# A change to a kernel

A Trainium2 kernel in raw Bass. Each change is traced through the code before it is run; then its result is given, and at the end why.

## The inputs

From the reference program:

~~~python
kernel_name = 'mk_macaron_d1_jaxref_r8_edc369'
_drawn_inputs = setup_inputs
def setup_inputs(seed: int=0):
    np.random.seed(seed)
    _w = jnp.asarray
    def _L0_attn_setup():
        import jax, jax.numpy as jnp
        import numpy as np
        D_MODEL = 128
        NUM_HEADS = 16
        B, S = (1, 512)
        key = jax.random.key(seed)
        kx, kq, kk, kv, ko = jax.random.split(key, 5)
        std = (1.0 / D_MODEL) ** 0.5
        def trunc(k):
            return std * jax.random.truncated_normal(k, -3.0, 3.0, (D_MODEL, D_MODEL), dtype=jnp.float32)
        return {'x': jax.random.normal(kx, (B, S, D_MODEL), dtype=jnp.float32), 'W_Q': trunc(kq), 'W_K': trunc(kk), 'W_V': trunc(kv), 'W_O': trunc(ko)}
    _L0_attn_in = _L0_attn_setup()
    def _L0_ffn_setup():
        import jax, jax.numpy as jnp
        import numpy as np
        NUM_EXPERTS = 8
        TOP_K = 2
        def _swiglu(x, w1, w2, w3):
            return jax.nn.silu(x @ w1) * (x @ w3) @ w2
        key = jax.random.key(seed)
        ks = jax.random.split(key, 9)
        B, S, D, H, E = (1, 128, 128, 128, NUM_EXPERTS)
        std = 0.02
        return {'x': jax.random.normal(ks[0], (B, S, D), jnp.float32), 'router_w': jax.random.normal(ks[1], (D, E), jnp.float32) * std, 'expert_bias': jnp.zeros((E,), jnp.float32), 'w1': jax.random.normal(ks[2], (E, D, H), jnp.float32) * std, 'w2': jax.random.normal(ks[3], (E, H, D), jnp.float32) * std, 'w3': jax.random.normal(ks[4], (E, D, H), jnp.float32) * std, 'sw1': jax.random.normal(ks[5], (D, H), jnp.float32) * std, 'sw2': jax.random.normal(ks[6], (H, D), jnp.float32) * std, 'sw3': jax.random.normal(ks[7], (D, H), jnp.float32) * std}
    _L0_ffn_in = _L0_ffn_setup()
    _d = {'L0_attn_x': _L0_attn_in['x'], 'L0_attn_W_Q': _L0_attn_in['W_Q'], 'L0_attn_W_K': _L0_attn_in['W_K'], 'L0_attn_W_V': _L0_attn_in['W_V'], 'L0_attn_W_O': _L0_attn_in['W_O'], 'L0_ffn_router_w': _L0_ffn_in['router_w'], 'L0_ffn_expert_bias': _L0_ffn_in['expert_bias'], 'L0_ffn_w1': _L0_ffn_in['w1'], 'L0_ffn_w2': _L0_ffn_in['w2'], 'L0_ffn_w3': _L0_ffn_in['w3'], 'L0_ffn_sw1': _L0_ffn_in['sw1'], 'L0_ffn_sw2': _L0_ffn_in['sw2'], 'L0_ffn_sw3': _L0_ffn_in['sw3']}
    _x0 = _d['L0_attn_x']
    _d['L0_attn_x'] = jax.random.normal(jax.random.fold_in(jax.random.key(seed), 1), (32, 256, 128), dtype=_x0.dtype)
    del _x0
    return _d
def setup_inputs(seed=0):
    import zlib
    import numpy as np
    out = dict(_drawn_inputs(seed))
    spreads = {'L0_ffn_expert_bias': (0.0, 0.8)}
    factors = {'L0_ffn_router_w': 8.0,
     'L0_ffn_w1': 8.0,
     'L0_ffn_w2': 8.0,
     'L0_ffn_w3': 8.0,
     'L0_ffn_sw1': 8.0,
     'L0_ffn_sw2': 8.0,
     'L0_ffn_sw3': 8.0}
    for name, (base, spread) in spreads.items():
        noise = np.random.default_rng([zlib.crc32(name.encode()), seed]).standard_normal(out[name].shape)
        drawn = base * np.exp(spread * noise) if base else spread * noise
        out[name] = jnp.asarray(drawn.astype(out[name].dtype))
    for name, factor in factors.items():
        out[name] = (out[name] * factor).astype(out[name].dtype)
    return out
~~~

## The kernel

This version passes the check below. Parts that the changes do not touch are left out, as marked.

~~~python
from contextlib import ExitStack
import concourse.bass as bass
from concourse import mybir
ALU = mybir.AluOpType
ACT = mybir.ActivationFunctionType
AX = mybir.AxisListType
F32 = mybir.dt.float32
F16 = mybir.dt.float16
BF16 = mybir.dt.bfloat16
P = 128
SEQ = 256
TILES = 4
CHUNK = TILES * P
CHUNKS = 32 * SEQ // CHUNK
EXPERTS = 8
STEPS = EXPERTS + 1
LAG = 3
LN_EPS = 1e-5
HEADS = 16
HEAD = P // HEADS
GROUPS = 4
ROWS = P // GROUPS
MAX_ROW = 3 * HEAD
SCALE = float(HEAD) ** -0.5
UNITS = 4
FAR = 1e30
GATE_PARTS = (0, 2, 7, 12, 17, 20)
GATE_STEPS = GATE_PARTS[-1]
DMA = 16
def run_pairs(eng, chunk):
    chunk(0, 0)
    chunk(1, 1)
    with eng.Fori(1, CHUNKS // 2 - 1) as pair:
        chunk(pair * 2, 0)
        chunk(pair * 2 + 1, 1)
    chunk(CHUNKS - 2, 0)
    chunk(CHUNKS - 1, 1)
def is_first(c):
    return isinstance(c, int) and c == 0
def is_last(c):
    return isinstance(c, int) and c == CHUNKS - 1
def exists(c):
    return not isinstance(c, int) or 0 <= c < CHUNKS
def wait_count(eng, sem, value):
    if not isinstance(value, int) or value > 0:
        eng.wait_ge(sem, value)
LN_STEPS = 2 * TILES
def norm_stats(dve, nc, c, x, buf, step, scaled):
    base = c * LN_STEPS
    wait_count(dve, scaled, c)
    for t in range(TILES):
        nc.vector.bn_stats(buf["stats"][:, t, :], x[:, c * TILES + t, :]).then_inc(step, 1)
    dve.wait_ge(step, base + TILES)
    nc.vector.memset(buf["spare"][:, :], 0.0)
    for t in range(TILES):
        nc.vector.bn_aggr(buf["moments"][:, t, :], buf["stats"][:, t, :]).then_inc(step, 1)
def norm_root(pool, nc, c, buf, step, rooted):
    pool.wait_ge(step, (c + 1) * LN_STEPS)
    nc.gpsimd.tensor_tensor(buf["var_eps"][:, :], buf["moments"][:, :, 1], buf["eps"][:, :], ALU.add).then_inc(rooted, 1)
    pool.wait_ge(rooted, 2 * c + 1)
    nc.gpsimd.tensor_tensor(buf["rstd"][:, :], buf["var_eps"][:, :], buf["power"][:, :], ALU.pow).then_inc(rooted, 1)
def norm_scale(dve, nc, c, x, buf, rooted, scaled):
    dve.wait_ge(rooted, 2 * c + 2)
    for t in range(TILES):
        last = nc.vector.tensor_scalar(buf["xn"][:, t, :], x[:, c * TILES + t, :], buf["moments"][:, t, 0:1],
                                       buf["rstd"][:, t:t + 1], ALU.subtract, ALU.mult)
    last.then_inc(scaled, 1)
def ffn_phase(nc, x, consts, w, phase, x_dram, out):
    with ExitStack() as ctx:
        def sb(name, shape, dt):
            return ctx.enter_context(nc.sbuf_tensor(f"{name}_{phase}", shape, dt))
        def bank(name):
            return ctx.enter_context(nc.psum_tensor(f"{name}_{phase}", [P, CHUNK], F32))
        def sem(name):
            return ctx.enter_context(nc.semaphore(f"{name}_{phase}"))
# ... lines 76 to 129 left out
            def norm(c, slot):
                if x_dram is not None:
                    dve.wait_ge(x_loaded[slot], ((c - slot) // 2 + 1) * DMA if isinstance(c, int)
                                else (c - slot) * (DMA // 2) + DMA)
                norm_stats(dve, nc, c, x, buf, ln_step, ln_done)
            def scale(c):
                wait_count(dve, xt_done, c)
                norm_scale(dve, nc, c, x, buf, ln_rooted, ln_done)
            def split_x(c, slot):
                dve.wait_ge(xhi_done, c + 1)
                nc.vector.tensor_tensor(xt_lo[slot][:, :], t_bank[:, :], xt_hi[slot][:, :],
                                        ALU.subtract).then_inc(xlo_done, 1)
# ... lines 142 to 146 left out
                def then(ins):
                    done[0] += 1
                    ins.then_inc(gate_step, 1)
                    if done[0] < last:
                        dve.wait_ge(gate_step, c * GATE_STEPS + done[0])
                def wide(v):
                    return v[:, :].unsqueeze(2).to_broadcast([P, TILES, EXPERTS])
# ... lines 154 to 210 left out
            def residual(c):
                dve.wait_ge(y_tok_done, c + 1)
                nc.vector.tensor_tensor(x[:, bass.ds(c * TILES, TILES), :], x[:, bass.ds(c * TILES, TILES), :],
                                        t_bank[:, :].rearrange("p (t d) -> p t d", d=P), ALU.add).then_inc(x_added, 1)
# ... lines 215 to 237 left out
        def _(pe):
            def turn_x(c):
                pe.wait_ge(ln_done, c + 1)
                wait_count(pe, x_added, c - 2)
                for t in range(TILES):
                    last = nc.tensor.transpose(t_bank[:, t * P:(t + 1) * P], xn[:, t, :], ident[:, :])
                last.then_inc(xt_done, 1)
            def router(c, slot):
                pe.wait_ge(xhi_done, c + 1)
                pe.wait_ge(xlo_done, c + 1)
                wait_count(pe, gate_t_done, c)
                for t in range(TILES):
                    tile = slice(t * P, (t + 1) * P)
                    pairs = ((xt_hi, w["router_hi"]), (xt_hi, w["router_lo"]), (xt_lo, w["router_hi"]))
                    for i, (xs, ws) in enumerate(pairs):
                        last = nc.tensor.matmul(logits[:, t, :], xs[slot][:, tile], ws[:, :],
                                                start=(i == 0), stop=(i == 2))
                last.then_inc(logits_done, 1)
            def turn_gates(c):
                pe.wait_ge(gates_done, c + 1)
                for t in range(TILES):
                    last = nc.tensor.transpose(gate_tp[:, t * P:(t + 1) * P], gate_parts[:, t, :],
                                               consts["ident16"][:, :])
                last.then_inc(gate_tp_done, 1)
            def up(c, slot, e):
                n, k = c * STEPS + e, (slot + e) % 2
                if e == 0:
                    pe.wait_ge(xhi_done, c + 1)
                    pe.wait_ge(xlo_done, c + 1)
                for dst, name, free, done in ((a_bank, "w1", silu_done, a_done), (b_bank, "w3", prod_done, b_done)):
                    wait_count(pe, free, n - 1)
                    pairs = ((w[name + "_hi"], xt_hi), (w[name + "_lo"], xt_hi), (w[name + "_hi"], xt_lo))
                    for i, (ws, xs) in enumerate(pairs):
                        last = nc.tensor.matmul(dst[k][:, :], ws[:, e, :], xs[slot][:, :], start=(i == 0), stop=(i == 2))
                    last.then_inc(done, 1)
            def spread_gate(c, slot, e):
                if e == 1:
                    pe.wait_ge(gate_t_done, c + 1)
                wait_count(pe, h_done, c * EXPERTS + e - 1)
                nc.tensor.matmul(gate_bank[:, :], select_gate[:, e - 1, :], gate_t[slot][:, :],
                                 start=True, stop=True).then_inc(gate_b_done, 1)
            def down(c, slot, e):
                n, k = c * STEPS + e, e % 3
                pe.wait_ge(hhi_done, n + 1)
                pe.wait_ge(hlo_done, n + 1)
                if e == 0:
                    wait_count(pe, yt_done, c)
                pairs = ((w["w2_hi"], h_hi), (w["w2_lo"], h_hi), (w["w2_hi"], h_lo))
                for i, (ws, hs) in enumerate(pairs):
                    last = nc.tensor.matmul(y_bank[:, :], ws[:, e, :], hs[k][:, :],
                                            start=(e == 0 and i == 0), stop=(e == STEPS - 1 and i == 2))
                last.then_inc(w2_done, 1)
            def turn_y(c):
                pe.wait_ge(yt_done, c + 1)
                pe.wait_ge(xlo_done, min(c + 2, CHUNKS) if isinstance(c, int) else c + 2)
                for t in range(TILES):
                    last = nc.tensor.transpose(t_bank[:, t * P:(t + 1) * P], yt[:, t * P:(t + 1) * P], ident[:, :])
                last.then_inc(y_tok_done, 1)
            def chunk(c, slot):
                for e in range(STEPS):
                    up(c, slot, e)
                    if e > 0:
                        spread_gate(c, slot, e)
                    if e == 0 and not is_last(c):
                        turn_x(c + 1)
                    if e >= LAG:
                        down(c, slot, e - LAG)
                    elif not is_first(c):
                        down(c - 1, 1 - slot, STEPS - LAG + e)
                    if e == 1 and not is_last(c):
                        router(c + 1, 1 - slot)
                    if e == 4 and not is_first(c):
                        turn_y(c - 1)
                    if e == 7 and not is_last(c):
                        turn_gates(c + 1)
            turn_x(0)
# ... lines 314 to 320 left out
        def _(act):
            def split_x(c, slot):
                act.wait_ge(xt_done, c + 1)
                wait_count(act, b_done, (c - 1) * STEPS)
                nc.scalar.activation(xt_hi[slot][:, :], t_bank[:, :], ACT.Copy).then_inc(xhi_done, 1)
            def expd(c):
                act.wait_ge(gate_step, c * GATE_STEPS + GATE_PARTS[1])
                nc.scalar.activation(g["expd"][:, :, :], g["shifted"][:, :, :], ACT.Exp).then_inc(expd_done, 1)
            def take_gates(c, slot):
                act.wait_ge(gate_tp_done, c + 1)
                wait_count(act, gate_b_done, (c - 1) * EXPERTS)
                nc.scalar.activation(gate_t[slot][:, :], gate_tp, ACT.Copy).then_inc(gate_t_done, 1)
            def silu_a(c, slot, e):
                n, k = c * STEPS + e, (slot + e) % 2
                act.wait_ge(a_done, n + 1)
                wait_count(act, prod_done, n - 1)
                nc.scalar.activation(silu[k][:, :], a_bank[k][:, :], ACT.Silu).then_inc(silu_done, 1)
            def split_h(c, slot, e):
                n, k = c * STEPS + e, e % 3
                if e == 0:
                    act.wait_ge(prod_done, n + 1)
                else:
                    act.wait_ge(h_done, c * EXPERTS + e)
                wait_count(act, w2_done, n - 2)
                wait_count(act, hlo_done, n - 2)
                nc.scalar.activation(h_hi[k][:, :], h[k][:, :], ACT.Copy).then_inc(hhi_done, 1)
            def take_y(c):
                act.wait_ge(w2_done, (c + 1) * STEPS)
                wait_count(act, y_tok_done, c)
                nc.scalar.activation(yt[:, :], y_bank[:, :], ACT.Copy, scale=0.5).then_inc(yt_done, 1)
            def chunk(c, slot):
                for e in range(STEPS):
                    silu_a(c, slot, e)
                    if e == 0 and not is_last(c):
                        split_x(c + 1, 1 - slot)
                    if e > 0:
                        split_h(c, slot, e - 1)
                    elif not is_first(c):
                        split_h(c - 1, 1 - slot, STEPS - 1)
                    if e == 3 and not is_first(c):
                        take_y(c - 1)
                    if e == 3 and not is_last(c):
                        expd(c + 1)
                    if e == 8 and not is_last(c):
                        take_gates(c + 1, 1 - slot)
            split_x(0, 0)
# ... lines 367 to 372 left out
        def _(pool):
            def low_part(c, e):
                n, k = c * STEPS + e, e % 3
                pool.wait_ge(hhi_done, n + 1)
                wait_count(pool, w2_done, n - 2)
                nc.gpsimd.tensor_tensor(h_lo[k][:, :], h[k][:, :], h_hi[k][:, :], ALU.subtract).then_inc(hlo_done, 1)
            def chunk(c, slot):
                for e in range(STEPS):
                    low_part(c, e)
                    if e == 5 and exists(c + 2):
                        norm_root(pool, nc, c + 2, buf, ln_step, ln_rooted)
            norm_root(pool, nc, 0, buf, ln_step, ln_rooted)
            norm_root(pool, nc, 1, buf, ln_step, ln_rooted)
            run_pairs(pool, chunk)
def split_weights(nc, consts, w, ffn, attn, bias, router):
    with ExitStack() as ctx:
        def sb(name, shape, dt):
            return ctx.enter_context(nc.sbuf_tensor(name, shape, dt))
        def sem(name):
            return ctx.enter_context(nc.semaphore(name))
# ... lines 393 to 395 left out
        turned_bank = ctx.enter_context(nc.psum_tensor("turned_bank", [P, 4 * P], F32))
# ... lines 397 to 403 left out
        def _(sp):
            for n in names:
                shared, routed = ffn[n]
                sp.dma_start(raw[n][:, 0, :], shared).then_inc(loaded, DMA)
                sp.dma_start(raw[n][:, 1:STEPS, :], routed.rearrange("e d h -> d e h")).then_inc(loaded, DMA)
            sp.dma_start(raw_router[:, :], router).then_inc(loaded, DMA)
            sp.dma_start(consts["bias"][:, :], bias.rearrange("(a e) -> a e", a=1).to_broadcast([P, EXPERTS])
                         ).then_inc(loaded, DMA)
            for n in attn:
                sp.dma_start(raw_attn[n][:, :], attn[n]).then_inc(loaded, DMA)
            sp.wait_ge(loaded, loads * DMA)
        @block.gpsimd
        def _(pool):
            nc.gpsimd.memset(zeros[:, :], 0.0).then_inc(zeroed, 1)
            pool.wait_ge(zeroed, 1)
            nc.gpsimd.affine_select(out=consts["ident"][:, :], in_=zeros[:, :], compare_op=ALU.not_equal, fill=1.0,
                                    base=0, pattern=[[-1, P]], channel_multiplier=1).then_inc(ident_done, 1)
            nc.gpsimd.affine_select(out=consts["causal"][:, :], in_=zeros[:, :], compare_op=ALU.is_ge, fill=-FAR,
                                    base=0, pattern=[[-1, P]], channel_multiplier=1).then_inc(tables, 1)
            nc.gpsimd.memset(consts["eps"][:, :], LN_EPS).then_inc(tables, 1)
            nc.gpsimd.memset(consts["power"][:, :], -0.5).then_inc(tables, 1)
            for e in range(EXPERTS):
                nc.gpsimd.memset(consts["order"][:, e:e + 1], float(EXPERTS - e)).then_inc(tables, 1)
        @block.tensor
        def _(pe):
            pe.wait_ge(loaded, loads * DMA)
            pe.wait_ge(ident_done, 1)
            for i, n in enumerate(attn):
                last = nc.tensor.transpose(turned_bank[:, i * P:(i + 1) * P], raw_attn[n][:, :], consts["ident"][:, :])
            last.then_inc(turned, 1)
        @block.scalar
        def _(act):
            act.wait_ge(loaded, loads * DMA)
            for n in names:
                nc.scalar.activation(w[n + "_hi"][:, :, :], raw[n][:, :, :], ACT.Copy).then_inc(hi_done, 1)
            nc.scalar.activation(w["router_hi"][:, :], raw_router[:, :], ACT.Copy).then_inc(hi_done, 1)
            act.wait_ge(turned, 1)
            nc.scalar.activation(w["attn_hi"][:, :, :], turned_bank[:, :].rearrange("p (i n) -> p i n", n=P),
                                 ACT.Copy).then_inc(hi_done, 1)
        @block.vector
        def _(dve):
            dve.wait_ge(ident_done, 1)
            ident = consts["ident"]
            nc.vector.tensor_copy(consts["ident16"][:, :], ident[:, :]).then_inc(tables, 1)
            nc.vector.tensor_copy(consts["ident_b"][:, :], ident[:, :]).then_inc(tables, 1)
            K = 2 * EXPERTS
# ... lines 450 to 461 left out
            nc.vector.tensor_tensor(w["attn_lo"][:, :, :], turned_bank[:, :].rearrange("p (i n) -> p i n", n=P),
                                    w["attn_hi"][:, :, :], ALU.subtract).then_inc(lo_done, 1)
            select_heads(nc, consts, tables)
def select_heads(nc, consts, tables):
    ident = consts["ident"][:, :].rearrange("p (g j d) -> p g j d", g=GROUPS, j=UNITS)
    for name, places in (("sel_q_hi", (0, 1)), ("sel_q_lo", (2,)), ("sel_k_hi", (0, 2)), ("sel_k_lo", (1,))):
        table = consts[name][:, :, :].rearrange("p g (j r) -> p g j r", r=ROWS)
        for place in range(ROWS // HEAD):
            dst = table[:, :, :, place * HEAD:(place + 1) * HEAD]
            if place in places:
                nc.vector.tensor_copy(dst, ident).then_inc(tables, 1)
            else:
                nc.vector.tensor_scalar(dst, ident, 0.0, None, ALU.mult).then_inc(tables, 1)
    nc.vector.tensor_reduce(consts["max_row"][:, :], consts["ident"][:, MAX_ROW:P:ROWS], AX.X,
                            ALU.add).then_inc(tables, 1)
JOBS = ["q", "k", "o10", "o11", "Q00", "K00", "y1", "Q01", "K01", "z1", "m10", "m11",
        "Q10", "K10", "o00", "o01", "Q11", "K11", "y0", "v", "z0", "x", "m00", "m01"]
SHIFT = {n: -2 if n == "x" else -1 if n in ("m00", "m01") or n[0] in "qkQKv" else 1 if n in ("o10", "o11", "y1", "z1")
         else 0 for n in JOBS}
def jobs_of(turn):
    return [n for n in JOBS if exists(turn - SHIFT[n])]
def job_at(c, name):
    if isinstance(c, int):
        turn = c + SHIFT[name]
        n = sum(len(jobs_of(t)) for t in range(-2, turn)) + jobs_of(turn).index(name)
        return n % 2, n // 2
    n = sum(len(jobs_of(t)) for t in range(-2, 1)) + (SHIFT[name] - 1) * len(JOBS) + JOBS.index(name)
    return n % 2, c * (len(JOBS) // 2) + n // 2
JOBS_BEHIND = ((("q", "k"), ("o10", "o11", "Q00", "K00"), ("y1", "Q01", "K01"), ("z1",)),
               (("Q10", "K10"), ("o00", "o01", "Q11", "K11"), ("y0", "v"), ("z0", "x")))
def attention_phase(nc, x, consts, w):
    with ExitStack() as ctx:
        def sb(name, shape, dt):
            return ctx.enter_context(nc.sbuf_tensor(f"{name}_at", shape, dt))
        def bank(name):
            return ctx.enter_context(nc.psum_tensor(f"{name}_at", [P, CHUNK], F32))
        def sem(name):
            return ctx.enter_context(nc.semaphore(f"{name}_at"))
        ident, ident16 = consts["ident"], consts["ident16"]
        buf = {
            "stats": sb("stats", [P, TILES, 6], F32), "moments": sb("moments", [P, TILES, 2], F32),
            "rstd": sb("rstd", [P, TILES], F32), "var_eps": sb("var_eps", [P, TILES], F32), "power": consts["power"],
            "eps": consts["eps"], "spare": sb("spare", [P, 1], F32),
            "xn": sb("xn", [P, TILES, P], F32),
        }
        xn = buf["xn"]
        xt_hi, xt_lo = sb("xt_hi", [P, CHUNK], F16), sb("xt_lo", [P, CHUNK], F16)
        part = {n: sb(n, [P, CHUNK], F16) for n in ("q_hi", "q_lo", "k_hi", "k_lo")}
        q_pack = [sb(f"q_pack{s}", [P, GROUPS, CHUNK], F16) for s in range(2)]
        k_pack = [sb(f"k_pack{s}", [P, GROUPS, CHUNK], F16) for s in range(2)]
        v_ones = [sb(f"v_ones{s}", [P, TILES, HEADS, ROWS], F32) for s in range(2)]
        neg_max = sb("neg_max", [P, 2, GROUPS, UNITS, ROWS], F16)
        probs = [sb(f"probs{s}", [P, 3, CHUNK], F32) for s in range(2)]
        o_t = [sb(f"o_t{s}", [P, UNITS, SEQ], F32) for s in range(2)]
        inv = sb("inv", [P, 2, UNITS, GROUPS], F32)
        y = sb("y", [P, 2, P], F32)
        yt_hi, yt_lo = sb("yt_hi", [P, SEQ], F16), sb("yt_lo", [P, SEQ], F16)
        score_bank = [bank(f"score{s}") for s in range(2)]
        prob_bank = [bank(f"prob{i}") for i in range(3)]
        o_bank = bank("o")
        job_bank = [bank(f"job{s}") for s in range(2)]
        job_written = [sem(f"job_written{s}") for s in range(2)]
        job_taken = [sem(f"job_taken{s}") for s in range(2)]
        ln_step, ln_rooted, ln_done, buffers_set = (sem(n) for n in ("ln_step", "ln_rooted", "ln_done", "buffers_set"))
        xhi_done, qkhi_done, yhi_done, inv_done = (sem(n) for n in ("xhi_done", "qkhi_done", "yhi_done", "inv_done"))
        mask_begun = sem("mask_begun")
        scored, max_done = sem("scored"), sem("max_done")
        st_done, exp_done, masked, pv_done, o_done = (
            sem(n) for n in ("st_done", "exp_done", "masked", "pv_done", "o_done"))
        block = ctx.enter_context(nc.Block())
        def take(eng, c, name):
            k, before = job_at(c, name)
            eng.wait_ge(job_written[k], before + 1)
            return job_bank[k], job_taken[k]
        def wait_taken(eng, c, name):
            k, before = job_at(c, name)
            eng.wait_ge(job_taken[k], before + 1)
        def packed(pack, name):
            b, half = int(name[1]), int(name[2])
            return pack[:, 2 * half:2 * half + 2, b * SEQ:(b + 1) * SEQ]
        def unit_rows(j):
            return slice(ROWS * j, ROWS * (j + 1))
        def turn_jobs(do, c, slot, names):
            for name in names:
                if exists(c - SHIFT[name]):
                    do(c - SHIFT[name], (slot - SHIFT[name]) % 2, name)
        @block.tensor
        def _(pe):
            def begin(c, name):
                k, before = job_at(c, name)
                wait_count(pe, job_taken[k], before)
                return job_bank[k], job_written[k]
            def product(dst, pairs):
                for n, (stationary, moving) in enumerate(pairs):
                    last = nc.tensor.matmul(dst, stationary, moving, start=(n == 0), stop=(n == 2))
                return last
            w_hi, w_lo = w["attn_hi"], w["attn_lo"]
            def job(c, slot, name):
                kind = name[0]
                if kind == "x":
                    pe.wait_ge(ln_done, c + 1)
                    dst, done = begin(c, name)
                    for t in range(TILES):
                        last = nc.tensor.transpose(dst[:, t * P:(t + 1) * P], xn[:, t, :], ident[:, :])
                elif kind in "qk":
                    wait_taken(pe, c, "x")
                    dst, done = begin(c, name)
                    i = "qk".index(kind)
                    last = product(dst[:, :], ((w_hi[:, i, :], xt_hi[:, :]), (w_lo[:, i, :], xt_hi[:, :]),
                                               (w_hi[:, i, :], xt_lo[:, :])))
                elif kind in "QK":
                    m, b, half = kind.lower(), int(name[1]), int(name[2])
                    wait_taken(pe, c, m)
                    dst, done = begin(c, name)
                    tokens = slice(b * SEQ, (b + 1) * SEQ)
                    for i in range(2):
                        tile = dst[:, i * SEQ:(i + 1) * SEQ]
                        nc.tensor.matmul(tile, consts[f"sel_{m}_hi"][:, 2 * half + i, :], part[m + "_hi"][:, tokens],
                                         start=True, stop=False)
                        last = nc.tensor.matmul(tile, consts[f"sel_{m}_lo"][:, 2 * half + i, :],
                                                part[m + "_lo"][:, tokens], start=False, stop=True)
                elif kind == "v":
                    dst, done = begin(c, name)
                    for t in range(TILES):
                        tile = slice(t * P, (t + 1) * P)
                        last = product(dst[:, tile], ((xt_hi[:, tile], w_hi[:, 2, :]), (xt_hi[:, tile], w_lo[:, 2, :]),
                                                      (xt_lo[:, tile], w_hi[:, 2, :])))
                elif kind == "o":
                    b, t = int(name[1]), int(name[2])
                    pe.wait_ge(o_done, c * 2 * UNITS + (b + 1) * UNITS)
                    dst, done = begin(c, name)
                    for j in range(UNITS):
                        last = nc.tensor.transpose(dst[:, j * P:(j + 1) * P], o_t[b][:, j, t * P:(t + 1) * P],
                                                   ident[:, :])
                elif kind == "y":
                    b = int(name[1])
                    wait_taken(pe, c, f"o{b}0")
                    wait_taken(pe, c, f"o{b}1")
                    dst, done = begin(c, name)
                    for t in range(2):
                        last = nc.tensor.transpose(dst[:, t * P:(t + 1) * P], y[:, t, :], ident[:, :])
                elif kind == "z":
                    wait_taken(pe, c, "y" + name[1])
                    dst, done = begin(c, name)
                    for t in range(2):
                        tile = slice(t * P, (t + 1) * P)
                        last = product(dst[:, tile], ((yt_hi[:, tile], w_hi[:, 3, :]), (yt_hi[:, tile], w_lo[:, 3, :]),
                                                      (yt_lo[:, tile], w_hi[:, 3, :])))
                elif kind == "m":
                    b, t = int(name[1]), int(name[2])
                    pe.wait_ge(max_done, c * 24 + (b + 1) * 12)
                    dst, done = begin(c, name)
                    for g in range(GROUPS):
                        last = nc.tensor.matmul(dst[:, g * P:(g + 1) * P],
                                                neg_max[:, t, g, :, :].rearrange("p j r -> p (j r)"), ident16[:, :],
                                                start=True, stop=True)
                last.then_inc(done, 1)
            def scores(c, slot, b, j):
                if j == 0:
                    wait_taken(pe, c, f"Q{b}1")
                    wait_taken(pe, c, f"K{b}1")
                rows, first = unit_rows(j), b * SEQ
                for i in range(3):
                    n = c * 24 + b * 12 + 3 * j + i
                    wait_count(pe, max_done, n - 1)
                    dst = score_bank[(3 * j + i) % 2]
                    groups = range(GROUPS) if i == 0 else range(2 * i - 2, 2 * i)
                    keys = P if i == 0 else SEQ
                    view = dst[:, :].rearrange("p (h k) -> p h k", k=keys)
                    nc.tensor.matmul(view[:, :, keys - P:keys], consts["ident_b"][:, :],
                                     consts["causal"][:, :].unsqueeze(1).to_broadcast([P, len(groups), P]),
                                     start=True, stop=False, skip_group_check=True)
                    q0 = first + (0 if i == 0 else P)
                    for h, g in enumerate(groups):
                        last = nc.tensor.matmul(view[:, h, :], q_pack[slot][rows, g, q0:q0 + P],
                                                k_pack[slot][rows, g, first:first + keys], start=False,
                                                stop=(h == len(groups) - 1), skip_group_check=True)
                    last.then_inc(scored, 1)
            def scores_t(c, slot, b, j):
                rows, first = unit_rows(j), b * SEQ
                unit = c * 2 * UNITS + b * UNITS + j
                if j == 0:
                    wait_taken(pe, c, f"m{b}0")
                    wait_taken(pe, c, f"m{b}1")
                for i in range(3):
                    wait_count(pe, exp_done, unit * 3 - 2 + i)
                    pe.wait_ge(buffers_set, 1)
                    keys = slice(first, first + P) if i < 2 else slice(first + P, first + SEQ)
                    queries = slice(keys.start, first + SEQ)
                    width = queries.stop - queries.start
                    for h, g in enumerate(range(2 * i, 2 * i + 2) if i < 2 else range(GROUPS)):
                        last = nc.tensor.matmul(prob_bank[i][:, h * width:(h + 1) * width],
                                                k_pack[slot][rows, g, keys], q_pack[slot][rows, g, queries],
                                                start=True, stop=True)
                    last.then_inc(st_done, 1)
            def weigh(c, slot, b, j):
                unit = c * 2 * UNITS + b * UNITS + j
                if j == 0 and b == 0:
                    wait_taken(pe, c, "v")
                pe.wait_ge(masked, unit * 2 + 2)
                wait_count(pe, o_done, unit)
                for t in range(2):
                    for g in range(GROUPS):
                        src = (probs[j % 2][:, g // 2, (g % 2) * SEQ:(g % 2 + 1) * SEQ] if t == 0
                               else probs[j % 2][:, 2, g * P:(g + 1) * P])
                        last = nc.tensor.matmul(o_bank[g * ROWS:(g + 1) * ROWS, t * P:SEQ],
                                                v_ones[slot][:, 2 * b + t, GROUPS * g + j, :], src,
                                                start=(t == 0), stop=(t == 1), skip_group_check=True)
                last.then_inc(pv_done, 1)
            def turn(c, slot):
                for b in range(2):
                    for j in range(UNITS):
                        scores_t(c, slot, b, j)
                        if b == 0:
                            scores(c, slot, 1, j)
                        elif exists(c + 1):
                            scores(c + 1, 1 - slot, 0, j)
                        if j > 0:
                            weigh(c, slot, b, j - 1)
                        elif b == 1:
                            weigh(c, slot, 0, UNITS - 1)
                        elif exists(c - 1):
                            weigh(c - 1, 1 - slot, 1, UNITS - 1)
                        turn_jobs(job, c, slot, JOBS_BEHIND[b][j])
                    turn_jobs(job, c, slot, ("m10", "m11") if b == 0 else ("m00", "m01"))
            turn_jobs(job, -2, 0, ("x",))
            turn_jobs(job, -1, 1, JOBS[:-3])
            turn_jobs(job, -1, 1, ("x",))
            for j in range(UNITS):
                scores(0, 0, 0, j)
            turn_jobs(job, -1, 1, ("m00", "m01"))
            run_pairs(pe, turn)
            weigh(CHUNKS - 1, 1, 1, UNITS - 1)
            turn_jobs(job, CHUNKS, 0, JOBS)
        @block.vector
        def _(dve):
            def norm(c):
                norm_stats(dve, nc, c, x, buf, ln_step, ln_done)
            def scale(c):
                if not is_first(c):
                    wait_taken(dve, c - 1, "x")
                norm_scale(dve, nc, c, x, buf, ln_rooted, ln_done)
            def job(c, slot, name):
                kind = name[0]
                if kind in "Kv":
                    return
                src, done = take(dve, c, name)
                if kind == "x":
                    dve.wait_ge(xhi_done, c + 1)
                    last = nc.vector.tensor_tensor(xt_lo[:, :], src[:, :], xt_hi[:, :], ALU.subtract)
                elif kind in "qk":
                    dve.wait_ge(qkhi_done, c * 2 + (1 if kind == "q" else 2))
                    last = nc.vector.tensor_tensor(part[kind + "_lo"][:, :], src[:, :], part[kind + "_hi"][:, :],
                                                   ALU.subtract)
                elif kind == "Q":
                    wait_count(dve, st_done, (c - 1) * 6 * UNITS)
                    last = nc.vector.tensor_copy(packed(q_pack[slot], name),
                                                 src[:, :].rearrange("p (g n) -> p g n", n=SEQ))
                elif kind == "m":
                    first = int(name[1]) * SEQ + int(name[2]) * P
                    q = q_pack[slot][:, :, first:first + P]
                    last = nc.vector.tensor_tensor(q, src[:, :].rearrange("p (g q) -> p g q", q=P), q, ALU.add)
                elif kind == "o":
                    b, t = int(name[1]), int(name[2])
                    o = src[:, :].rearrange("p (j g r) -> p j g r", j=UNITS, r=ROWS)
                    nc.vector.reciprocal(inv[:, t, :, :], o[:, :, :, HEAD]).then_inc(inv_done, 1)
                    dve.wait_ge(inv_done, c * 4 + 2 * b + t + 1)
                    last = nc.vector.tensor_tensor(y[:, t, :].rearrange("p (g j d) -> p j g d", j=UNITS, d=HEAD),
                                                   o[:, :, :, 0:HEAD],
                                                   inv[:, t, :, :].unsqueeze(3).to_broadcast([P, UNITS, GROUPS, HEAD]),
                                                   ALU.mult)
                elif kind == "y":
                    dve.wait_ge(yhi_done, c * 2 + int(name[1]) + 1)
                    last = nc.vector.tensor_tensor(yt_lo[:, :], src[:, 0:SEQ], yt_hi[:, :], ALU.subtract)
                elif kind == "z":
                    rows = x[:, bass.ds(c * TILES + 2 * int(name[1]), 2), :]
                    last = nc.vector.tensor_tensor(rows, rows, src[:, 0:SEQ].rearrange("p (t d) -> p t d", d=P),
                                                   ALU.add)
                last.then_inc(done, 1)
            def maxima(c, b, j):
                for i in range(3):
                    n = c * 24 + b * 12 + 3 * j + i
                    dve.wait_ge(scored, n + 1)
                    src = score_bank[(3 * j + i) % 2][:, :].rearrange("p (h k) -> p h k", k=P if i == 0 else SEQ)
                    dst = (neg_max[:, 0, :, j, MAX_ROW] if i == 0 else neg_max[:, 1, 2 * i - 2:2 * i, j, MAX_ROW])
                    nc.vector.tensor_reduce(dst, src, AX.X, ALU.max, negate=True).then_inc(max_done, 1)
            def turn(c, slot):
                for b in range(2):
                    for j in range(UNITS):
                        if b == 0:
                            maxima(c, 1, j)
                        elif exists(c + 1):
                            maxima(c + 1, 0, j)
                        if b == 1 and j == 1 and exists(c + 2):
                            norm(c + 2)
                        if b == 1 and j == 2 and exists(c + 2):
                            scale(c + 2)
                        turn_jobs(job, c, slot, JOBS_BEHIND[b][j])
                    turn_jobs(job, c, slot, ("m10", "m11") if b == 0 else ("m00", "m01"))
            nc.vector.memset(neg_max[:, :, :, :, :].rearrange("p a b c d -> p (a b c d)"), 0.0)
            for s in range(2):
                v = v_ones[s][:, :, :, :].rearrange("p t h r -> p (t h) r")
                nc.vector.memset(v[:, :, HEAD + 1:ROWS], 0.0)
                last = nc.vector.memset(v[:, :, HEAD:HEAD + 1], 1.0)
            last.then_inc(buffers_set, 1)
            norm(0)
            scale(0)
            turn_jobs(job, -2, 0, ("x",))
            turn_jobs(job, -1, 1, JOBS[:-3])
            norm(1)
            scale(1)
            turn_jobs(job, -1, 1, ("x",))
            dve.wait_ge(buffers_set, 1)
            for j in range(UNITS):
                maxima(0, 0, j)
            turn_jobs(job, -1, 1, ("m00", "m01"))
            run_pairs(dve, turn)
            turn_jobs(job, CHUNKS, 0, JOBS)
        @block.scalar
        def _(act):
            def job(c, slot, name):
                kind = name[0]
                if kind in "Qmoz":
                    return
                if kind == "y":
                    b = int(name[1])
                    if b == 1:
                        wait_taken(act, c, "z0")
                    elif not is_first(c):
                        wait_taken(act, c - 1, "z1")
                src, done = take(act, c, name)
                if kind == "x":
                    nc.scalar.activation(xt_hi[:, :], src[:, :], ACT.Copy).then_inc(xhi_done, 1)
                elif kind in "qk":
                    nc.scalar.activation(part[kind + "_hi"][:, :], src[:, :], ACT.Copy).then_inc(qkhi_done, 1)
                elif kind == "K":
                    nc.scalar.activation(packed(k_pack[slot], name), src[:, :].rearrange("p (g n) -> p g n", n=SEQ),
                                         ACT.Identity, bias=consts["max_row"][:, :]).then_inc(done, 1)
                elif kind == "v":
                    nc.scalar.activation(v_ones[slot][:, :, :, 0:HEAD],
                                         src[:, :].rearrange("p (t h d) -> p t h d", t=TILES, d=HEAD),
                                         ACT.Copy).then_inc(done, 1)
                elif kind == "y":
                    nc.scalar.activation(yt_hi[:, :], src[:, 0:SEQ], ACT.Copy).then_inc(yhi_done, 1)
            def exponents(c, b, j):
                unit = c * 2 * UNITS + b * UNITS + j
                for i in range(3):
                    act.wait_ge(st_done, unit * 3 + i + 1)
                    if i == 0:
                        wait_count(act, pv_done, unit - 1)
                    nc.scalar.activation(probs[j % 2][:, i, :], prob_bank[i][:, :], ACT.Exp,
                                         scale=SCALE).then_inc(exp_done, 1)
            def take_o(c, b, j):
                unit = c * 2 * UNITS + b * UNITS + j
                act.wait_ge(pv_done, unit + 1)
                nc.scalar.activation(o_t[b][:, j, :], o_bank[:, 0:SEQ], ACT.Copy).then_inc(o_done, 1)
            def turn(c, slot):
                for b in range(2):
                    for j in range(UNITS):
                        exponents(c, b, j)
                        if j > 0:
                            take_o(c, b, j - 1)
                        elif b == 1:
                            take_o(c, 0, UNITS - 1)
                        elif exists(c - 1):
                            take_o(c - 1, 1, UNITS - 1)
                        turn_jobs(job, c, slot, JOBS_BEHIND[b][j])
            act.wait_ge(buffers_set, 1)
            turn_jobs(job, -2, 0, ("x",))
            turn_jobs(job, -1, 1, JOBS[:-3])
            turn_jobs(job, -1, 1, ("x",))
            run_pairs(act, turn)
            take_o(CHUNKS - 1, 1, UNITS - 1)
            turn_jobs(job, CHUNKS, 0, JOBS)
        @block.gpsimd
        def _(pool):
            def mask(c, b, j):
                unit = c * 2 * UNITS + b * UNITS + j
                for i in range(2):
                    pool.wait_ge(exp_done, unit * 3 + 2 + i)
                    pool.sem_inc(mask_begun, 1)
                    p = (probs[j % 2][:, 0:2, :].rearrange("p i (h q) -> p (i h) q", q=SEQ)[:, :, 0:P] if i == 0
                         else probs[j % 2][:, 2, :].rearrange("p (h q) -> p h q", q=P))
                    nc.gpsimd.affine_select(out=p, in_=p, compare_op=ALU.is_ge, fill=0.0, base=0,
                                            pattern=[[0, GROUPS], [1, P]], channel_multiplier=-1).then_inc(masked, 1)
            def turn(c, slot):
                for b in range(2):
                    for j in range(UNITS):
                        mask(c, b, j)
                        if b == 1 and j == 1 and exists(c + 2):
                            norm_root(pool, nc, c + 2, buf, ln_step, ln_rooted)
            norm_root(pool, nc, 0, buf, ln_step, ln_rooted)
            norm_root(pool, nc, 1, buf, ln_step, ln_rooted)
            run_pairs(pool, turn)
def macaron_kernel(nc, L0_attn_x, L0_attn_W_Q, L0_attn_W_K, L0_attn_W_V, L0_attn_W_O, L0_ffn_router_w,
                   L0_ffn_expert_bias, L0_ffn_w1, L0_ffn_w2, L0_ffn_w3, L0_ffn_sw1, L0_ffn_sw2, L0_ffn_sw3, out):
    with ExitStack() as ctx:
        def sb(name, shape, dt):
            return ctx.enter_context(nc.sbuf_tensor(name, shape, dt))
        x = sb("x", [P, CHUNKS * TILES, P], F32)
        consts = {
            "ident": sb("ident", [P, P], F32), "ident16": sb("ident16", [P, P], F16),
            "ident_b": sb("ident_b", [P, P], BF16), "causal": sb("causal", [P, P], BF16),
            "bias": sb("bias", [P, EXPERTS], F32), "order": sb("order", [P, EXPERTS], F32),
            "power": sb("power", [P, TILES], F32), "eps": sb("eps", [P, TILES], F32),
            "max_row": sb("max_row", [P, 1], F32),
            "select_gate": sb("select_gate", [2 * EXPERTS, EXPERTS, P], F16),
        }
        for n in ("sel_q_hi", "sel_q_lo", "sel_k_hi", "sel_k_lo"):
            consts[n] = sb(n, [P, GROUPS, P], F16)
        w = {f"{n}_{part}": sb(f"{n}_{part}", [P, STEPS, P], F16)
             for n in ("w1", "w3", "w2") for part in ("hi", "lo")}
        for part in ("hi", "lo"):
            w["router_" + part] = sb("router_" + part, [P, EXPERTS], F16)
            w["attn_" + part] = sb("attn_" + part, [P, 4, P], F16)
        ffn = {"w1": (L0_ffn_sw1, L0_ffn_w1), "w3": (L0_ffn_sw3, L0_ffn_w3), "w2": (L0_ffn_sw2, L0_ffn_w2)}
        attn = {"wq": L0_attn_W_Q, "wk": L0_attn_W_K, "wv": L0_attn_W_V, "wo": L0_attn_W_O}
        x_dram = L0_attn_x.rearrange("b s d -> (b s) d")
        out_dram = out.rearrange("b s d -> (b s) d")
        split_weights(nc, consts, w, ffn, attn, L0_ffn_expert_bias, L0_ffn_router_w)
        ffn_phase(nc, x, consts, w, 0, x_dram, None)
        attention_phase(nc, x, consts, w)
        ffn_phase(nc, x, consts, w, 1, None, out_dram)
_INS = ['L0_attn_x', 'L0_attn_W_Q', 'L0_attn_W_K', 'L0_attn_W_V', 'L0_attn_W_O', 'L0_ffn_router_w',
        'L0_ffn_expert_bias', 'L0_ffn_w1', 'L0_ffn_w2', 'L0_ffn_w3', 'L0_ffn_sw1', 'L0_ffn_sw2', 'L0_ffn_sw3']
_OUTS = [((32, 256, 128), 'float32')]
def kernel(**inputs):
# ... lines 889 to 894 left out
    for name in _INS:
        a = _np.ascontiguousarray(inputs[name])
        arrays[f"in_{name}_dram"] = a
        args.append(nc.dram_tensor(f"in_{name}_dram", a.shape, _mybir.dt.from_np(a.dtype), kind="ExternalInput").ap())
    for i, (shape, dtype) in enumerate(_OUTS):
        dt = _mybir.dt.from_np(_np.dtype(dtype))
        args.append(nc.dram_tensor(f"out_{i}_dram", shape, dt, kind="ExternalOutput").ap())
    macaron_kernel(nc, *args)
    r = _run(nc, [arrays], core_ids=[0])
    got = tuple(r.results[0][f"out_{i}_dram"] for i in range(len(_OUTS)))
    return got[0]
~~~

## The check

Each version is built for the chip and then run in the instruction-level simulator with its race detector on. The run must end, and the outputs must be finite and agree with the reference within bounds. A version can fail by a data race, a semaphore race, a deadlock, NaN or inf, wrong values, a read of memory that it has not written, or a refusal by the build. The simulator fills memory that was never written with NaN and refuses most reads of bytes that still belong to an earlier tile.

## Change 1, to the kernel above

~~~diff
--- before.py
+++ after.py
@@ -474,8 +474,8 @@
                 nc.vector.tensor_scalar(dst, ident, 0.0, None, ALU.mult).then_inc(tables, 1)
     nc.vector.tensor_reduce(consts["max_row"][:, :], consts["ident"][:, MAX_ROW:P:ROWS], AX.X,
                             ALU.add).then_inc(tables, 1)
-JOBS = ["q", "k", "o10", "o11", "Q00", "K00", "y1", "Q01", "K01", "z1", "m10", "m11",
-        "Q10", "K10", "o00", "o01", "Q11", "K11", "y0", "v", "z0", "x", "m00", "m01"]
+JOBS = ["q", "k", "o10", "o11", "Q00", "K00", "Q01", "K01", "y1", "m10", "m11", "z1",
+        "Q10", "K10", "o00", "o01", "Q11", "K11", "y0", "v", "m00", "m01", "z0", "x"]
 SHIFT = {n: -2 if n == "x" else -1 if n in ("m00", "m01") or n[0] in "qkQKv" else 1 if n in ("o10", "o11", "y1", "z1")
          else 0 for n in JOBS}
 def jobs_of(turn):
@@ -487,8 +487,8 @@
         return n % 2, n // 2
     n = sum(len(jobs_of(t)) for t in range(-2, 1)) + (SHIFT[name] - 1) * len(JOBS) + JOBS.index(name)
     return n % 2, c * (len(JOBS) // 2) + n // 2
-JOBS_BEHIND = ((("q", "k"), ("o10", "o11", "Q00", "K00"), ("y1", "Q01", "K01"), ("z1",)),
-               (("Q10", "K10"), ("o00", "o01", "Q11", "K11"), ("y0", "v"), ("z0", "x")))
+JOBS_BEHIND = ((("q", "k"), ("o10", "o11", "Q00", "K00"), ("Q01", "K01", "y1"), ("m10", "m11", "z1")),
+               (("Q10", "K10"), ("o00", "o01", "Q11", "K11"), ("y0", "v"), ("m00", "m01", "z0", "x")))
 def attention_phase(nc, x, consts, w):
     with ExitStack() as ctx:
         def sb(name, shape, dt):
@@ -510,7 +510,7 @@
         q_pack = [sb(f"q_pack{s}", [P, GROUPS, CHUNK], F16) for s in range(2)]
         k_pack = [sb(f"k_pack{s}", [P, GROUPS, CHUNK], F16) for s in range(2)]
         v_ones = [sb(f"v_ones{s}", [P, TILES, HEADS, ROWS], F32) for s in range(2)]
-        neg_max = sb("neg_max", [P, 2, GROUPS, UNITS, ROWS], F16)
+        neg_max = [sb(f"neg_max{b}", [P, 2, GROUPS, UNITS, ROWS], F16) for b in range(2)]
         probs = [sb(f"probs{s}", [P, 3, CHUNK], F32) for s in range(2)]
         o_t = [sb(f"o_t{s}", [P, UNITS, SEQ], F32) for s in range(2)]
         inv = sb("inv", [P, 2, UNITS, GROUPS], F32)
@@ -536,6 +536,10 @@
         def wait_taken(eng, c, name):
             k, before = job_at(c, name)
             eng.wait_ge(job_taken[k], before + 1)
+        def unit_ahead(c, slot, b, j):
+            at = b * UNITS + j + UNITS + 1
+            later, at = divmod(at, 2 * UNITS)
+            return (c + later, (slot + later) % 2, *divmod(at, UNITS)) if exists(c + later) else None
         def packed(pack, name):
             b, half = int(name[1]), int(name[2])
             return pack[:, 2 * half:2 * half + 2, b * SEQ:(b + 1) * SEQ]
@@ -613,15 +617,15 @@
                     dst, done = begin(c, name)
                     for g in range(GROUPS):
                         last = nc.tensor.matmul(dst[:, g * P:(g + 1) * P],
-                                                neg_max[:, t, g, :, :].rearrange("p j r -> p (j r)"), ident16[:, :],
+                                                neg_max[b][:, t, g, :, :].rearrange("p j r -> p (j r)"), ident16[:, :],
                                                 start=True, stop=True)
                 last.then_inc(done, 1)
-            def scores(c, slot, b, j):
-                if j == 0:
+            def scores(c, slot, b, j, parts=(0, 1, 2)):
+                if j == 0 and parts[0] == 0:
                     wait_taken(pe, c, f"Q{b}1")
                     wait_taken(pe, c, f"K{b}1")
                 rows, first = unit_rows(j), b * SEQ
-                for i in range(3):
+                for i in parts:
                     n = c * 24 + b * 12 + 3 * j + i
                     wait_count(pe, max_done, n - 1)
                     dst = score_bank[(3 * j + i) % 2]
@@ -672,24 +676,24 @@
                 for b in range(2):
                     for j in range(UNITS):
                         scores_t(c, slot, b, j)
-                        if b == 0:
-                            scores(c, slot, 1, j)
-                        elif exists(c + 1):
-                            scores(c + 1, 1 - slot, 0, j)
+                        ahead = unit_ahead(c, slot, b, j)
+                        if ahead:
+                            scores(*ahead, parts=(0, 1))
                         if j > 0:
                             weigh(c, slot, b, j - 1)
                         elif b == 1:
                             weigh(c, slot, 0, UNITS - 1)
                         elif exists(c - 1):
                             weigh(c - 1, 1 - slot, 1, UNITS - 1)
+                        if ahead:
+                            scores(*ahead, parts=(2,))
                         turn_jobs(job, c, slot, JOBS_BEHIND[b][j])
-                    turn_jobs(job, c, slot, ("m10", "m11") if b == 0 else ("m00", "m01"))
             turn_jobs(job, -2, 0, ("x",))
-            turn_jobs(job, -1, 1, JOBS[:-3])
-            turn_jobs(job, -1, 1, ("x",))
+            turn_jobs(job, -1, 1, JOBS[:-4])
             for j in range(UNITS):
                 scores(0, 0, 0, j)
-            turn_jobs(job, -1, 1, ("m00", "m01"))
+            turn_jobs(job, -1, 1, JOBS[-4:])
+            scores(0, 0, 1, 0)
             run_pairs(pe, turn)
             weigh(CHUNKS - 1, 1, 1, UNITS - 1)
             turn_jobs(job, CHUNKS, 0, JOBS)
@@ -743,23 +747,23 @@
                     n = c * 24 + b * 12 + 3 * j + i
                     dve.wait_ge(scored, n + 1)
                     src = score_bank[(3 * j + i) % 2][:, :].rearrange("p (h k) -> p h k", k=P if i == 0 else SEQ)
-                    dst = (neg_max[:, 0, :, j, MAX_ROW] if i == 0 else neg_max[:, 1, 2 * i - 2:2 * i, j, MAX_ROW])
+                    dst = (neg_max[b][:, 0, :, j, MAX_ROW] if i == 0 else neg_max[b][:, 1, 2 * i - 2:2 * i, j, MAX_ROW])
                     nc.vector.tensor_reduce(dst, src, AX.X, ALU.max, negate=True).then_inc(max_done, 1)
             def turn(c, slot):
                 for b in range(2):
                     for j in range(UNITS):
-                        if b == 0:
-                            maxima(c, 1, j)
-                        elif exists(c + 1):
-                            maxima(c + 1, 0, j)
+                        if j == UNITS - 1:
+                            turn_jobs(job, c, slot, JOBS_BEHIND[b][j][:2])
+                        ahead = unit_ahead(c, slot, b, j)
+                        if ahead:
+                            maxima(ahead[0], *ahead[2:])
                         if b == 1 and j == 1 and exists(c + 2):
                             norm(c + 2)
                         if b == 1 and j == 2 and exists(c + 2):
                             scale(c + 2)
-                        turn_jobs(job, c, slot, JOBS_BEHIND[b][j])
-                    turn_jobs(job, c, slot, ("m10", "m11") if b == 0 else ("m00", "m01"))
-            nc.vector.memset(neg_max[:, :, :, :, :].rearrange("p a b c d -> p (a b c d)"), 0.0)
+                        turn_jobs(job, c, slot, JOBS_BEHIND[b][j][2 if j == UNITS - 1 else 0:])
             for s in range(2):
+                nc.vector.memset(neg_max[s][:, :, :, :, :].rearrange("p a b c d -> p (a b c d)"), 0.0)
                 v = v_ones[s][:, :, :, :].rearrange("p t h r -> p (t h) r")
                 nc.vector.memset(v[:, :, HEAD + 1:ROWS], 0.0)
                 last = nc.vector.memset(v[:, :, HEAD:HEAD + 1], 1.0)
@@ -767,14 +771,14 @@
             norm(0)
             scale(0)
             turn_jobs(job, -2, 0, ("x",))
-            turn_jobs(job, -1, 1, JOBS[:-3])
+            turn_jobs(job, -1, 1, JOBS[:-4])
             norm(1)
             scale(1)
-            turn_jobs(job, -1, 1, ("x",))
             dve.wait_ge(buffers_set, 1)
             for j in range(UNITS):
                 maxima(0, 0, j)
-            turn_jobs(job, -1, 1, ("m00", "m01"))
+            turn_jobs(job, -1, 1, JOBS[-4:])
+            maxima(0, 1, 0)
             run_pairs(dve, turn)
             turn_jobs(job, CHUNKS, 0, JOBS)
         @block.scalar
@@ -828,8 +832,7 @@
                         turn_jobs(job, c, slot, JOBS_BEHIND[b][j])
             act.wait_ge(buffers_set, 1)
             turn_jobs(job, -2, 0, ("x",))
-            turn_jobs(job, -1, 1, JOBS[:-3])
-            turn_jobs(job, -1, 1, ("x",))
+            turn_jobs(job, -1, 1, JOBS)
             run_pairs(act, turn)
             take_o(CHUNKS - 1, 1, UNITS - 1)
             turn_jobs(job, CHUNKS, 0, JOBS)
~~~

### Trace

1. The hunks in order.
 - `JOBS`: y1, z1, m10/m11, m00/m01, z0 and x are reordered, which moves `job_at` indices and hence banks `job_bank[0/1]` and counts of `job_written`/`job_taken`.
 - `JOBS_BEHIND`: the m jobs join the j=3 groups.
 - `neg_max`: one F16 tensor becomes two, indexed by b.
 - `unit_ahead`: new helper giving the unit five ahead.
 - PE job "m": reads `neg_max[b]`.
 - `scores`: takes `parts`; Q/K waits only when parts start at 0.
 - PE `turn`: scores parts (0, 1), `weigh`, part (2,), then all jobs; the trailing m call is removed. PE prologue: `JOBS[:-4]`, four `scores`, `JOBS[-4:]`, `scores(0, 0, 1, 0)`.
 - DVE `maxima`: writes `neg_max[b]`.
 - DVE `turn`: at j=3 the first two jobs precede `maxima`; the memset moves into the loop over s.
 - DVE prologue: x of chunk 1 comes after the first maxima; `maxima(0, 1, 0)` is added.
 - ACT prologue: one call over `JOBS`.

2. Job order. Is the concatenation of `JOBS_BEHIND` the same as `JOBS`? First half: q k, o10 o11 Q00 K00, Q01 K01 y1, m10 m11 z1. Second half: Q10 K10, o00 o01 Q11 K11, y0 v, m00 m01 z0 x. It is identical to `JOBS`, so index parity and `before` describe the issue order. In turn -1 the existing jobs are q, k, Q00, K00, Q01, K01, Q10, K10, Q11, K11, v, m00, m01 (chunk 0) and x (chunk 1). `JOBS[:-4]` ends at v, and `JOBS[-4:]` gives m00, m01, x, with z0 absent. The numbering agrees.

3. `unit_ahead` by hand. (b,j) = (0,0) gives at = 5, so (c,1,1); (0,1) gives (c,1,2); (0,2) gives (c,1,3); (0,3) gives at = 8, so (c+1,0,0); (1,0) to (1,2) give (c+1,0,1) to (c+1,0,3); (1,3) gives (c+1,1,0). With the prologue covering (0,0,*) and (0,1,0), each unit is scored once and in order. At c=15 the units past the end give None. Slots follow `(slot + later) % 2`, which is correct.

4. Are Q and K ready when scores run this early? `scores(c+1,0,0)` at (0,3) waits for Q01 and K01 of c+1, which PE issues at (0,2). `scores(c+1,1,0)` at (1,3) waits for Q11 and K11, issued at (1,1). Both producers lie earlier on PE, and DVE (Q) and ACT (K) take them at (0,2) and (1,1) too, ahead of anything that needs these scores, so these waits can be met.

5. `neg_max` reuse. Could `maxima(c+1,0,0)` overwrite `neg_max[0]` while m00/m01 of chunk c still read it? DVE's `take` of m01 of chunk c is in turn c-1 at (1,3), and it waits on `job_written`, raised by the PE matmuls that read the buffer. `maxima(c,1,0)` follows the take of m10/m11 of chunk c-1 likewise. The memsets of both buffers precede the instruction that raises `buffers_set`, and `dve.wait_ge(buffers_set, 1)` precedes the first maximum. Overwriting is excluded in DVE's queue order.

6. Prologue counts. Chunk 0: `maxima(0, 0, j)` for four j raises `max_done` to 12. PE's m00 waits for `0*24 + 12`; the four `scores` before it need at most 10. PE's x of chunk 1 waits for `ln_done` 2, given by `scale(1)` ahead of the maxima. ACT's single pass over `JOBS` reaches x and raises `xhi_done`, for which DVE waits. PE's `scores(0, 0, 1, 0)` has n = 12, 13, 14 and waits for 11, 12, 13; the 13 is the first increment of DVE's `maxima(0, 1, 0)`, which comes after DVE's takes of m00, m01, x, all issued by PE before these scores. The prologue runs through, leaving `max_done` at 15.

7. Turn 0, j = 0, 1, 2 of b = 0. PE's units ahead are (0,1,1), (0,1,2), (0,1,3), n from 15 to 23. For (0,1,1): n = 15, 16, 17 wait for 14, 15, 16. The 16 needs DVE's `maxima` i=0 of that unit. At j = 0 DVE calls `maxima` before any job, so it meets `scored` 16 from PE's part 0 and increments. The same holds at j = 1 and 2, where the `[...][0:]` slice takes all jobs after the maxima. `weigh(0, 0, 0, ·)` relies on ACT and Pool, which need PE's earlier `scores_t`. The count is now 24.

8. Turn 0, (0,3). PE order: `scores_t(0, 0, 0, 3)`, `scores(*ahead, parts=(0, 1))` with ahead = (1, 1, 0, 0), `weigh(0, 0, 0, 2)`, `scores(*ahead, parts=(2,))`, and only then `turn_jobs(job, c, slot, JOBS_BEHIND[b][j])` = m10, m11, z1.
 - Part 0: n = 24, `wait_count(pe, max_done, n - 1)` needs 23.
 - Part 1: n = 25, needs 24. Met by the 24 maxima of chunk 0.
 - Part 2: n = 26, needs 25. Increment 25 is `maxima(1, 0, 0)` with i = 0.

9. Where does DVE make increment 25? At j = 3 its first action is `turn_jobs(job, c, slot, JOBS_BEHIND[b][j][:2])`, that is m10 and m11; `maxima(ahead[0], *ahead[2:])` follows. SHIFT of m10 is 0, so for c = 0 it exists and is not skipped. Its `take` executes `eng.wait_ge(job_written[k], before + 1)`, where `before` counts every earlier job of that bank, so only PE's own m10 completes the count.

10. Is there any other source of progress? PE's m10 lies behind part 2 in PE's stream, and a wait in an engine's stream holds what follows; the Trainium skill's page on the tensor engine has matmuls starting and completing in program order, with only weight loads pulled ahead. `max_done` is incremented only in DVE's `maxima`, and `job_written` only by PE's `last.then_inc(done, 1)`. Thus PE waits for `max_done` 25, which DVE makes after m10, while DVE waits for m10, which PE issues after that wait. ACT and Pool supply neither count. The cycle depends on no timing.

11. The other j = 3 place, (1,3), has the same shape: PE runs parts 0, 1, 2 of (c+1,1,0), with part 2 needing `(c+1)*24 + 13`, before m00; DVE takes m00 of chunk c+1 before `maxima(c+1,1,0)`. It would stop as well, but (0,3) of turn 0 comes first.

12. Other reads. PSUM `score_bank` keeps its alternation: within a unit indices 3j+i run 0 to 11 for each b, and 12 is even, so crossing from b to the next keeps parity, with the n - 1 wait freeing the bank two parts back. The y and z order keeps y1 before z1 and y0 before z0, and the previous z take precedes each `yt_hi` overwrite on ACT through `wait_taken`. No race is met before the stop.

13. Weighing. The left-out lines are outside the attention phase and do not supply these semaphores. The stop is certain on every schedule once the attention phase reaches turn 0, b = 0, j = 3; no earlier fault was found in this phase. Forecast: the run hangs with PE on `max_done` and DVE on `job_written`.

Verdict before the run: it deadlocks (chance of passing: 3 in 100).

### Result

The version deadlocked.

~~~text
DeadlockException: Deadlock detected!
simulate(): machine quiescent with 23 timeline(s) still parked — deadlock:
  core 0 I-3588: parked on SemWait { wait: SyncWait { sync_type: semaphore, id: 148, ant_name: Some("max_done_at"), wait_mode: sem_ge_imm, wait_value: Some(25), wait_reg: None }, receive_overhead_ns: 29 }
  core 0 I-6590: parked on SemWait { wait: SyncWait { sync_type: semaphore, id: 135, ant_name: Some("job_written1_at"), wait_mode: sem_ge_imm, wait_value: Some(11), wait_reg: None }, receive_overhead_ns: 7 }
[cut]
~~~

## Trying a fix

Steps 8 to 10 found this fault: I-3588 waits for `max_done_at` 25, the wait before part 2, and I-6590 for `job_written1_at` 11, `take` of m10; the message is cut after these. A repair must have PE issue the m pair before part 2, mirroring DVE; one edit covers (1,3).

~~~diff
--- before.py
+++ after.py
@@ -686,7 +686,9 @@
                         elif exists(c - 1):
                             weigh(c - 1, 1 - slot, 1, UNITS - 1)
+                        early = 2 if j == UNITS - 1 else 0
+                        turn_jobs(job, c, slot, JOBS_BEHIND[b][j][:early])
                         if ahead:
                             scores(*ahead, parts=(2,))
-                        turn_jobs(job, c, slot, JOBS_BEHIND[b][j])
+                        turn_jobs(job, c, slot, JOBS_BEHIND[b][j][early:])
             turn_jobs(job, -2, 0, ("x",))
             turn_jobs(job, -1, 1, JOBS[:-4])
~~~

Both m jobs need only the finished chunk half's maxima (24 at the first stop) and banks freed by j = 2 jobs, so DVE can take them and reach increment 25. Job order and `job_at` counts stay. The m additions touch query columns whose scores are finished, and the two `neg_max` tensors separate readers from new maxima. The remaining risk is a later cycle or race in turns the run never reached; none was found, so passing is likely. Chance of passing: 90 in 100.

The patched version passed the check.

The run confirms that the attention phase now passes both j = 3 places in every turn in the simulator; the patched version was not run on a chip. The patch cures the fault, because PE issues the m pair ahead of the wait that the pair was stuck behind. Part 2 now stands behind that pair in PE's stream. The word "must" before the run was too strong: moving DVE's m pair behind its `maxima` at j = 3 would break this cycle too, since part 2 would then need nothing that stands behind the take of the pair; that version was not run. The printed prologue already has matching orders on PE and DVE, so no other place needs mending.

## Why change 1 failed

The rule that decides the case comes from the code: a wait holds everything behind it in its engine's stream, so two waits form a cycle when each awaited increment lies behind the other wait. Before the change the m jobs stood after the j loop on both PE and DVE, so all the scores and maxima of that half came first on each engine. A chip would hang too (not run): the Trainium skill's page on debugging hangs names unsatisfiable semaphore waits as a cause.

The trace in hindsight. The forecast was right, and steps 8 to 10 decided it.

Step 12 is false in "within a unit indices 3j+i run 0 to 11 for each b": one unit has three indices, and 0 to 11 spans the four units of one b. The bank parity it draws still holds.

Recounted and right: 15 after the prologue, 24 after j = 2, and n = 24 to 26. Step 11's second cycle at (1,3) is real in the code, though no run reached it, since (0,3) stops first; the patched version issues m00 and m01 ahead of part 2 there too. Its pass also settles the doubts on `neg_max` reuse and job order, for the simulator only.

To carry over. When jobs are moved ahead of other work on one engine, compare the new order with the partner engine's: for each wait, check that the awaited increment does not stand behind a wait on something the first engine issues later, whether directly or through other engines. Do it for every trip of the loop, with the trips whose order differs (here j = 3) included.
